# A change to a kernel

A Trainium2 kernel in raw Bass. Each change is traced through the code before it is run; then its result is given, and at the end why.

## The inputs

From the reference program:

~~~python
kernel_name = 'mk_vit_tower_d4_tok_img1024_r4_1d1927'
~~~

The reference program's inputs, by name, type and shape:

~~~text
x: float32 [16, 3, 96, 96]
L0_tok_cls_token: float32 [1, 1, 256]
L0_tok_cls_pos_embedding: float32 [1, 1, 256]
L0_tok_ln1_g: float32 [768]
L0_tok_ln1_b: float32 [768]
L0_tok_W: float32 [768, 256]
L0_tok_bias: float32 [256]
L0_tok_ln2_g: float32 [256]
L0_tok_ln2_b: float32 [256]
L0_attn_Wq: float32 [256, 256]
L0_attn_bq: float32 [256]
L0_attn_Wk: float32 [256, 256]
L0_attn_bk: float32 [256]
L0_attn_Wv: float32 [256, 256]
L0_attn_bv: float32 [256]
L0_attn_Wo: float32 [256, 256]
L0_attn_bo: float32 [256]
L0_attn_Weq: float32 [256, 256]
L0_attn_beq: float32 [256]
L0_attn_Wek: float32 [256, 256]
L0_attn_bek: float32 [256]
L0_attn_amp_w: float32 [16, 256]
L0_attn_amp_b: float32 [16]
L0_attn_ph_w: float32 [16, 256]
L0_attn_ph_b: float32 [16]
L0_attn_mix_w: float32 [16, 16, 16]
L0_attn_mix_b: float32 [16, 16]
L0_attn_ln_g: float32 [256]
L0_attn_ln_b: float32 [256]
L0_ffn_router_weight: float32 [16, 256]
L0_ffn_router_bias: float32 [16]
L0_ffn_gate_up_proj: float32 [16, 256, 512]
L0_ffn_gate_up_bias: float32 [16, 512]
L0_ffn_down_proj: float32 [16, 256, 256]
L0_ffn_down_bias: float32 [16, 256]
L1_attn_wq: float32 [2, 256, 128]
L1_attn_wk: float32 [2, 256, 128]
L1_attn_wv: float32 [2, 256, 128]
L1_attn_wo: float32 [2, 128, 256]
L1_ffn_Wr: float32 [256, 8]
L1_ffn_W1: float32 [8, 256, 352]
L1_ffn_W2: float32 [8, 256, 352]
L1_ffn_W3: float32 [8, 352, 256]
L2_attn_Wq: float32 [256, 256]
L2_attn_bq: float32 [256]
L2_attn_Wk: float32 [256, 256]
L2_attn_bk: float32 [256]
L2_attn_Wv: float32 [256, 256]
L2_attn_bv: float32 [256]
L2_attn_Wo: float32 [256, 256]
L2_attn_bo: float32 [256]
L2_ffn_w_ln1: float32 [256]
L2_ffn_w_ln2: float32 [256]
L2_ffn_W_kvd: float32 [256, 64]
L2_ffn_W_qd: float32 [256, 64]
L2_ffn_W_ku: float32 [64, 128]
L2_ffn_W_qu: float32 [64, 128]
L2_ffn_W_vu: float32 [64, 256]
L2_ffn_W_ropeq: float32 [64, 128]
L2_ffn_W_ropek: float32 [256, 128]
L2_ffn_W_o: float32 [256, 256]
L2_ffn_Wg_s: float32 [256, 256]
L2_ffn_Wu_s: float32 [256, 256]
L2_ffn_Wd_s: float32 [256, 256]
L2_ffn_Wg_r: float32 [7, 256, 256]
L2_ffn_Wu_r: float32 [7, 256, 256]
L2_ffn_Wd_r: float32 [7, 256, 256]
L2_ffn_W_router: float32 [256, 7]
L2_ffn_routing_bias: float32 [7]
L3_attn_in_proj_weight: float32 [768, 256]
L3_attn_in_proj_bias: float32 [768]
L3_attn_out_proj_weight: float32 [256, 256]
L3_attn_out_proj_bias: float32 [256]
L3_ffn_router_w: float32 [8, 256]
L3_ffn_w1: float32 [8, 256, 1024]
L3_ffn_w2: float32 [8, 1024, 256]
~~~

## The kernel

This version passes the check below. Parts that the changes do not touch are left out, as marked.

~~~python
from contextlib import ExitStack
import numpy as np
import concourse.bass as bass
from concourse import mybir
F32 = mybir.dt.float32
F32R = mybir.dt.float32r
U32 = mybir.dt.uint32
ALU = mybir.AluOpType
ACT = mybir.ActivationFunctionType
AX = mybir.AxisListType
P = 128
IMAGES, SEQ, D = 16, 37, 256
# ... lines 13 to 20 left out
KT = D // P
# ... lines 22 to 31 left out
L2_E = 8
# ... lines 33 to 42 left out
WEIGHTS = {
# ... lines 44 to 48 left out
    "mla": [("mla_lat", KT * P), ("mla_q", D), ("mla_qrot", D), ("mla_k_lat", D), ("mla_k", KT * D),
            ("mla_krot", KT * D), ("mla_v", D), ("mla_o", KT * D), ("mla_router", KT * 8)],
    "l3": [(n, KT * D) for n in ("l3_q", "l3_k", "l3_v", "l3_o")] + [("l3_router", KT * L3_E)],
# ... lines 52 to 57 left out
for layer in ("l1", "l3"):
    WEIGHT_AT.update({n: (FIRST_COLS + at, width) for n, (at, width) in offsets(WEIGHTS[layer])[0].items()})
WEIGHT_ROOM = FIRST_COLS + max(offsets(WEIGHTS[layer])[1] for layer in ("l1", "l3"))
COL_AT, COL_COLS = offsets([
    ("ln1_g", PK), ("ln1_b", PK), ("l0_bq", 2), ("l0_bk", 2), ("l0_beq", 2), ("l0_bek", 2), ("l0_bv", 2),
    ("l2_bq", 2), ("l2_bk", 2), ("w_ln1", 2), ("w_ln2", 2), ("l3_bq", 2), ("l3_bk", 2)])
ROW_AT, ROW_COLS = offsets([
    ("cls", D), ("cls_pos", D), ("ln2_g", D), ("ln2_b", D), ("tok_b", D), ("l0_bv", D), ("l0_bo", D),
    ("l0_ln_g", D), ("l0_ln_b", D), ("l0_mixb", 2 * D), ("l0_ampphb", 2 * HEADS), ("l0_rb", L0_E),
    ("l2_bv", D), ("l2_bo", D), ("mla_rb", 8), ("l3_bv", D), ("l3_bo", D)])
# ... lines 68 to 76 left out
def constants():
# ... lines 78 to 103 left out
    c["cos1"] = np.concatenate([np.cos(rad), np.cos(rad)], 1).T.astype(f)
    c["sin1"] = np.concatenate([-np.sin(rad), np.sin(rad)], 1).T.astype(f)
    inv = (f(1.0) / np.power(f(10000.0), np.arange(0, 8, 2, dtype=f) / f(8))).astype(f)
    ang = (j.astype(f)[:, None] * inv[None]).astype(f)
    cos8, sin8 = np.concatenate([np.cos(ang)] * 2, 1), np.concatenate([-np.sin(ang), np.sin(ang)], 1)
    head_cos = np.concatenate([np.ones((SEQ, 8)), cos8], 1)
    head_sin = np.concatenate([np.zeros((SEQ, 8)), sin8], 1)
# ... lines 111 to 115 left out
    pe = np.concatenate([np.sin(xa), np.cos(xa), np.sin(ya), np.cos(ya)], 1).astype(f)
# ... lines 117 to 128 left out
    c["in_halves"] = np.tile(np.concatenate([np.arange(HCH), np.full(2 * HCH - CHUNK, -1), np.arange(HCH, CHUNK)]).astype(f)[None], (P, 1))
# ... lines 130 to 141 left out
    return np.concatenate([c[n].reshape(P, -1) for n in CONST_AT], 1).astype(f)
# ... lines 143 to 145 left out
def ordered(eng, sem, start=0):
# ... lines 147 to 169 left out
def build(nc, a, out):
    with ExitStack() as ctx:
        names = set()
        retired = []
        def sb(name, shape, dt=F32, where=ctx):
            return where.enter_context(nc.sbuf_tensor(name, shape, dt))
        def sem(name, where=None):
            assert name not in names
            names.add(name)
            if where is None:
                return ctx.enter_context(nc.semaphore(name))
            retired.append(nc.alloc_semaphore(name))
            return retired[-1]
# ... lines 183 to 192 left out
        xn = sb("xn", [P, TILES, D])
# ... lines 194 to 196 left out
        def weight(name, k=KT):
            at, width = WEIGHT_AT[name]
            return w_sb[:, at:at + width].rearrange("p (k n) -> p k n", k=k)
# ... lines 200 to 202 left out
        def row(name, n=None):
            at, width = ROW_AT[name]
            return row_sb[:, at:at + (n or width)]
# ... lines 206 to 334 left out
        l0_width, l3_width = 3 * KT * D, 4096
        expert_w = []
        s_w = [sem("expert_w0"), sem("expert_w1")]
        fetched = [0, 0]
        def fetch(sp, name, width, e, u):
            sp.dma_start(expert_w[0][:, u, 0:width], a[name][bass.ds(e, 1), :, :].rearrange("e p n -> p (e n)"))\
                .then_inc(s_w[u], 16)
        def tokens():
            with ExitStack() as st:
# ... lines 344 to 355 left out
                vector, gpsimd, tensor, scalar = norm_parts(h, xn, follow=values_of("l0", value_terms("l0_v")))
                ON_ACT = 4
                tok_w = weight("tok_w", PK)
# ... lines 359 to 369 left out
                with nc.Block() as block:
# ... lines 371 to 414 left out
                    def _(pool):
# ... lines 416 to 431 left out
                        pool.tensor_tensor(row("cls"), row("cls"), row("cls_pos"), ALU.add).then_inc(s_cls, 1)
# ... lines 433 to 490 left out
                    def _(dve):
# ... lines 492 to 494 left out
                        def fix(t):
                            if t == 0:
                                dve.wait_ge(s_cls, 1)
                            link(dve.tensor_scalar(fixed[:, t, :], row("ln2_b"), const("is_patch")[:, t:t + 1], None,
                                                   ALU.mult))
                            dve.scalar_tensor_tensor(out=fixed[:, t, :], in0=row("cls"), scalar=const("is_cls")[:, t:t + 1],
                                                     in1=fixed[:, t, :], op0=ALU.mult, op1=ALU.add).then_inc(s_fix, 1)
                        def first(g):
# ... lines 503 to 512 left out
                            for t in range(t0, t1):
                                signal(dve.scalar_tensor_tensor(out=h[:, t, :], in0=z[t], scalar=mv2[:, t, 0:1],
                                                                in1=row("ln2_g"), op0=ALU.subtract, op1=ALU.mult))
# ... lines 516 to 575 left out
        def attend(tag, placed, later, ctx_fm, q_fm, k_fm, eq_fm=None, ek_fm=None, mask=None, mask_op=None, scale=1.0, then=None):
# ... lines 577 to 584 left out
            with ExitStack() as st:
# ... lines 586 to 606 left out
                with nc.Block() as block:
                    @block.sync
                    def _(sp):
                        place(sp, later)
                        if then is not None:
                            then(sp)
# ... lines 613 to 755 left out
        def project(tag, layer, jobs, v_terms, v_bias=None, v_tm=None, pads=(), between=None, prepare=None, then=None, layers=(), made=True):
# ... lines 757 to 765 left out
            with ExitStack() as st:
# ... lines 767 to 775 left out
                with nc.Block() as block:
# ... lines 777 to 804 left out
                    def _(dve):
# ... lines 806 to 828 left out
                        for i, ((_, _, dst, bias, _, _), half) in enumerate(units):
# ... lines 830 to 846 left out
                            elif slot % 2:
                                dve.wait_ge(s_unit, i + 1)
                                dst, src = dst[:, c0:c0 + HALF], ps[:, slot, 0:HALF]
                                if bias is None:
                                    dve.tensor_copy(dst, src).then_inc(s_free[slot], 1)
                                else:
                                    dve.tensor_scalar(dst, src, bias, None, ALU.add).then_inc(s_free[slot], 1)
                            other_stage("dve", dve, i)
                    @block.scalar
                    def _(act):
                        if not rot:
                            for i, ((_, _, dst, bias, _, _), half) in enumerate(units):
                                slot, c0 = i % slots, half * HALF
                                if slot % 2 == 0:
                                    act.wait_ge(s_unit, i + 1)
                                    act.activation(dst[:, c0:c0 + HALF], ps[:, slot, 0:HALF], ACT.Identity,
                                                   bias=0.0 if bias is None else bias).then_inc(s_free[slot], 1)
# ... lines 864 to 889 left out
                    def _(sp):
# ... lines 891 to 896 left out
                        if then is not None:
                            then(sp)
                        for name in layers:
                            load(sp, name)
        def plain(w_name, dst, bias=None):
            w = weight(w_name)
            return [([(w[:, k, m * P:(m + 1) * P], x_fm[:, k, :]) for k in range(KT)], None, dst[:, m, :],
                     None if bias is None else col(bias, m), None, None) for m in range(KT)]
        def value_terms(w_name):
            return [(weight(w_name)[:, k, :], x_fm[:, k, :]) for k in range(KT)]
        def project_out(tag, ctx_fm, w_name, bias, target, norm_args, affine=None, to=None):
            two = affine is not None or to is not None
            vector, gpsimd, tensor, scalar = norm_parts(*norm_args)
            with ExitStack() as st:
                s_mm, s_add, s_bias, s_var, s_rstd, s_off = (
                    sem(f"{tag}_{n}", st) for n in ("omm", "oadd", "obias", "ovar", "orstd", "ooff"))
                with nc.Block() as block:
                    @block.tensor
                    def _(pe):
                        for t in range(TILES):
                            for k in range(KT):
                                mm = pe.matmul(ps[:, 4 + t // 2, (t % 2) * D:(t % 2 + 1) * D],
                                               ctx_fm[:, k, t * P:(t + 1) * P],
                                               weight(w_name)[:, k, :], start=(k == 0), stop=(k == KT - 1))
# ... lines 921 to 929 left out
                    def _(pool):
                        if bias is not None:
                            for t in range(TILES):
                                pool.tensor_tensor(target[:, t, :], target[:, t, :], bias, ALU.add)\
# ... lines 934 to 943 left out
                    def _(dve):
                        link, signal, wait, count = ordered(dve, s_add)
                        def value(t):
                            if bias is not None:
# ... lines 948 to 978 left out
        def mix_values(st, v_fm, v_tm):
# ... lines 980 to 991 left out
            def tensor(pe, i):
                if i == 3:
                    for t in range(TILES):
                        for k in range(KT):
                            mm = pe.matmul(ps[:, 4, t * 32:(t + 1) * 32], x_fm[:, k, t * P:(t + 1) * P],
                                           weight("l0_ampph")[:, k, :], start=(k == 0), stop=(k == KT - 1))
                    mm.then_inc(s_ap, 1)
                t = i - FIRST
                if 0 <= t < TILES:
                    if t >= 3:
                        pe.wait_ge(s_sup, t - 2)
                    for k in range(KT):
                        mm = pe.matmul(ps[:, 5 + t % 3, k * D:(k + 1) * D], v_fm[:, k, t * P:(t + 1) * P],
                                       weight("l0_mix")[:, k, :], start=True, stop=True)
# ... lines 1006 to 1014 left out
            def vector(dve, i):
                if i == 3:
# ... lines 1017 to 1019 left out
                    link(dve.tensor_tensor(
                        ap_[:, :, :], ps[:, 4, 0:TILES * 32].rearrange("p (t n) -> p t n", t=TILES),
                        spread(row("l0_ampphb"), "p (a n) -> p a n", [P, TILES, 32], a=1), ALU.add))
# ... lines 1023 to 1033 left out
                if 0 <= t < TILES:
# ... lines 1035 to 1039 left out
                    link(dve.tensor_tensor(bank, bank, row("l0_mixb"), ALU.add))
# ... lines 1041 to 1182 left out
                        sp.dma_start(v_bd[q * S:(q + 1) * S, b0:b1, :, q, 0:HD].rearrange("p b k d -> p (b k) d"),
                                     src[:, b0:b1, :, q, :].rearrange("s b k d -> s (b k) d"))\
                            .then_inc(s_placed[part], 16)
            return v_bd, s_clear, s_placed, clear, place, {"dve": clear_piece}, s_clear_v
        def attend_across(placed, ctx_fm, q_fm, k_fm, scale):
            groups, S = L3_GROUPS, IMAGES
            tag = "l3a"
            ON_POOL, AT_FIRST = 3, 2
            v_bd, s_clear, s_placed, _, place, _, s_clear_v = placed
            with ExitStack() as st:
                q_st = sb(f"{tag}_q_st", [P, 2, KT, 4, 32], where=st)
                k_bd = sb(f"{tag}_k_bd", [P, 2, 4, KT, HPT, S], where=st)
                shifted = sb(f"{tag}_shifted", [P, 2, HEADS, S], where=st)
                top = sb(f"{tag}_top", [P, 2, HEADS], where=st)
                probs = sb(f"{tag}_probs", [P, 2, HEADS * S], where=st)
                p_fm = sb(f"{tag}_p_fm", [P, 2, KT, P], where=st)
                recip = sb(f"{tag}_recip", [P, 2, HEADS], where=st)
                ctx_tm = sb(f"{tag}_ctx_tm", [P, 2, HEADS, HD], where=st)
                s_stage, s_kbd, s_kbd_v, s_scores, s_shift, s_probs, s_pt, s_pfm, s_av, s_ctx, \
                    s_ct, s_ctfm, s_soft, s_norm, s_zero = (sem(f"{tag}_{n}", st) for n in (
                        "stage", "kbd", "kbd_v", "scores", "shift", "probs", "pt", "pfm", "av",
                        "ctx", "ct", "ctfm", "soft", "norm", "zero"))
                def positions(fm, g, n=4):
                    cols = fm[:, :, bass.ds(g * 4, TOKENS)]
                    return cols.rearrange("p k (s b) -> p k b s", b=SEQ)[:, :, 0:n, :]
                hm = spread(const("headmask"), "p (a h o) -> p a h o", [P, KT, HPT, S], a=1, o=1)
                def block_diagonal(eng, n, u, c):
                    src = k_fm[:, :, bass.ds(n * 4 + c, TOKENS)]
                    src = src.rearrange("p k (s b) -> p k b s", b=SEQ)[:, :, 0:1, :]
                    return eng.tensor_tensor(k_bd[:, u, c, :, :, :], src.broadcast_to([P, KT, HPT, S]), hm, ALU.mult)
                with nc.Block() as block:
# ... lines 1214 to 1219 stand in the diff
                            if not has(n):
                                return
                            if has(n - 2):
                                pool.wait_ge(s_scores, n - 1)
                            for c in range(AT_FIRST if isinstance(n, int) and n == 0 else ON_POOL):
                                block_diagonal(pool, n, u, c).then_inc(s_kbd, 1)
                        pipeline(pool, groups, 0, step)
                    @block.scalar
                    def _(act):
                        act.preload_act_table(ACT.Exp)
                        act.sem_inc(s_ctfm, 1)
                        def stage(n, u):
                            act.activation(q_st[:, u, :, :, 0:S], positions(q_fm, n), ACT.Copy).then_inc(s_stage, 1)
                        def step(n, u, r, has):
                            if isinstance(n, int) and n == 0:
                                act.wait_ge(s_zero, 2)
                                stage(0, 0)
                            if has(n - 1):
                                act.wait_ge(s_pt, n)
                                act.activation(p_fm[:, 1 - u, :, :].rearrange("p k r -> p (k r)"),
                                               ps[:, 4, 0:KT * P], ACT.Copy).then_inc(s_pfm, 1)
                            if has(n) and has(n + 1):
                                if has(n - 1):
                                    act.wait_ge(s_scores, n)
                                stage(n + 1, 1 - u)
                            if has(n - 2):
                                act.wait_ge(s_ct, n - 1)
                                real = 4 if not isinstance(n, int) or n - 2 < groups - 1 else SEQ - 4 * (groups - 1)
                                src = ps[:, 7, 0:KT * P].rearrange("p (k c s) -> p k c s", k=KT, c=4)
                                act.activation(positions(ctx_fm, n - 2, real), src[:, :, 0:real, 0:S],
                                               ACT.Copy).then_inc(s_ctfm, 1)
# ... lines 1251 to 1365 left out
        def tiled_experts(tag, w_in, E, top, widths, router, bias=None, clipped=False, down_b=None,
                          dense=None, source=None, then=None, after=None):
            NT = (TOKENS * top + E * (P - 1)) // P
            RING, ROWS, YS = 4, 4, 3
            S, first = (0, 0) if dense is None else (TILES, 1)
            source = xn if source is None else source
            MT, H = len(widths), sum(widths)
            bias_at = 2 * KT * H
# ... lines 1374 to 1381 left out
            with ExitStack() as st:
# ... lines 1383 to 1395 left out
                if dense is None:
                    down_w, s_dw, down_ready = sb(f"{tag}_down_w", [P, E, MT * D], where=st), sem(f"{tag}_dw", st), 16
                else:
                    dense_w, s_dense, dense_ready, down_w, s_dw, down_ready, residual, x_scale = dense
# ... lines 1400 to 1448 left out
                vector, gpsimd, tensor, scalar = norm_parts(h, xn, follow=values_of(after, value_terms(f"{after}_v")))
                RW = router.shape[2]
                x_steps = 1 if dense is None else KT
# ... lines 1452 to 1460 left out
                with nc.Block() as block:
                    @block.sync
                    def _(sp):
                        sp.dma_start(x_dram.rearrange("(t p) d -> p t d", p=P), source[:, :, :]).then_inc(s_xd, 16)
                        if dense is None:
# ... lines 1466 to 1483 left out
                        if then is not None:
                            then(sp)
                    @block.gpsimd
                    def _(pool):
# ... lines 1488 to 1502 left out
                        if dense is not None:
# ... lines 1504 to 1525 left out
                    def _(pe):
# ... lines 1527 to 1537 left out
                        def list_rows():
                            pe.wait_ge(s_marks, 1 + top if dense is None else 2)
# ... lines 1540 to 1573 left out
                        if dense is None:
# ... lines 1575 to 1585 left out
                        for n in range(S + NT + 1):
                            r = n - S
                            if n < S:
                                w_n, x_n = dense_w, x_fm[:, :, n * P:(n + 1) * P]
# ... lines 1590 to 1594 left out
                            if r < NT:
                                for which, s_made in ((0, s_gate), (1, s_up)):
# ... lines 1597 to 1601 left out
                                    for m in range(MT):
                                        for k in range(KT):
                                            c = (which * KT + k) * H + m * P
# ... lines 1605 to 1616 left out
                            if n >= 1:
# ... lines 1618 to 1621 left out
                                for m in range(MT):
                                    if e < S:
                                        own = dense_w[:, width + m * D:width + (m + 1) * D]
# ... lines 1625 to 1646 left out
                    def _(act):
                        for i, table in enumerate(("before", "ones")):
                            act.activation(tables[:, i, :], const(table), ACT.Copy).then_inc(s_tables, 1)
                        if dense is not None:
# ... lines 1651 to 1658 left out
                        act.activation(probs[:, :, :], probs[:, :, :], ACT.Exp if dense is None else ACT.Sigmoid)\
                            .then_inc(s_exp, 1)
                        act.preload_act_table(ACT.Silu)
                        def copy_x(n):
# ... lines 1663 to 1665 left out
                            if dense is None:
# ... lines 1667 to 1672 left out
                        if dense is None:
                            copy_x(0)
                        for n in range(S + NT + 1):
# ... lines 1676 to 1678 left out
                            if n < NT and clipped:
# ... lines 1680 to 1685 left out
                                for m in range(MT):
                                    c = bias_at + MT + m
                                    act.activation(up_sb[:, n % 2, m * P:(m + 1) * P], ps[:, 1, m * P:(m + 1) * P],
                                                   ACT.Identity, bias=ring[:, n % RING, c:c + 1]).then_inc(s_upb, 1)
# ... lines 1690 to 1716 left out
                    def _(dve):
                        link, signal, wait, _ = ordered(dve, s_chain)
                        red3 = spread(red[:, :], "p (t o) -> p t o", [P, TILES, E], o=1)
                        score = lg[:, :, :] if dense is None else probs[:, :, :]
# ... lines 1721 to 1723 left out
                        if bias is None:
                            link(dve.tensor_copy(score, logits))
                        else:
                            link(dve.tensor_tensor(score, logits, spread(bias, "p (a e) -> p a e", [P, TILES, E], a=1),
# ... lines 1728 to 1732 left out
                        def shares():
                            if dense is None:
# ... lines 1735 to 1745 left out
                            if dense is not None:
# ... lines 1747 to 1762 left out
                        def hidden_dense(n):
                            if dense is not None:
# ... lines 1765 to 1809 left out
                        if dense is not None:
# ... lines 1811 to 1856 left out
                        if dense is None:
# ... lines 1858 to 1933 left out
        def column_experts(tag, held, w_in, E, top, H, R, gu_by, dn_by, after, ahead=(), bias=None, dense=None, source=None,
# ... lines 1935 to 1939 left out
            S, first = (0, 0) if dense is None else (TILES, 1)
            N = S + NS
            source = xn if source is None else source
            x_steps = 1 if dense is None else KT
            MT = -(-H // P)
            joint = 2 * H <= 512
            GU = 2 * KT * H
# ... lines 1947 to 1951 left out
            with ExitStack() as st:
# ... lines 1953 to 1982 left out
                own_gu = sb(f"{tag}_own_gu", [P, G - 1, 2, GU], where=st)
                own_dn = sb(f"{tag}_own_dn", [P, G - 1, MT * D], where=st)
                xg_tm = row_sb[:, YS * D:(YS + ROWS) * D].rearrange("p (u d) -> p u d", d=D)
                xg_fm = const("pe")[:, 0:2 * KT * P].rearrange("p (u k r) -> p u k r", u=2, k=KT)
                gate_sb = sb(f"{tag}_gate_sb", [P, 2, H], where=st)
                hid = const("pe")[:, 2 * KT * P:2 * (KT + MT) * P].rearrange("p (u r) -> p u r", u=2)
                hid_fm = row_sb[:, (YS + ROWS) * D:(YS + ROWS) * D + 2 * MT * P].rearrange("p (u r) -> p u r", u=2)
                if S:
                    dense_w, s_dense, dense_ready, residual, x_scale = dense
                    y_dense = sb(f"{tag}_y_dense", [P, S, D], where=st)
                    s_fold, s_base = sem(f"{tag}_fold", st), sem(f"{tag}_base", st)
                y_tm = row_sb[:, 0:YS * D].rearrange("p (u d) -> p u d", d=D)
                back = w_all[:, :, :].rearrange("p e n -> p (e n)")[:, 0:top * TILES * D]\
                    .rearrange("p (i t d) -> p i t d", i=top, t=TILES)
                (s_chain, s_raw, s_exp, s_tables, s_zero, s_pad, s_chosen, s_cnt, s_expert, s_in, s_marks,
                 s_hits, s_sums, s_rows, s_to, s_xd) = (
                    sem(f"{tag}_r{n}", st) for n in ("chain", "raw", "exp", "tables", "zero", "pad", "chosen", "cnt",
                                                     "expert", "in", "marks", "hits", "sums", "rows", "to", "xd"))
                s_xt, s_xfm, s_gate, s_up, s_silu, s_hid, s_ht, s_hfm, s_down, s_ytm, s_diag, s_sum = (
                    sem(f"{tag}_{n}", st) for n in ("xt", "xfm", "gate", "up", "silu", "hid", "ht", "hfm", "down", "ytm",
                                                    "diag", "sum"))
                s_gu = [None] + [[sem(f"{tag}_gu{c}_{u}", st) for u in range(2)] for c in range(1, G)]
                s_dn = [None] + [sem(f"{tag}_dn{c}", st) for c in range(1, G)]
                s_x = [sem(f"{tag}_x{u}", st) for u in range(ROWS)]
                s_y = [sem(f"{tag}_y{u}", st) for u in range(YS)]
                s_back = [sem(f"{tag}_back{t}", st) for t in range(TILES)]
                vector, gpsimd, tensor, scalar = norm_parts(h, xn, follow=values_of(after, value_terms(f"{after}_v")))
                real = [P if t < TILES - 1 else LAST for t in range(TILES)]
                pairs = [(i, t) for i in range(top) for t in range(TILES)]
                unit = {"dve": 1, "act": 1, "pool": 1, "sp": 16}
                mine = {who: ([c + 1 for c, w in enumerate(gu_by) if w == who],
# ... lines 2014 to 2023 stand in the diff
                def gate_at(n):
                    return made_at(n, 0)[:, 0:H]
                def up_at(n):
                    return made_at(n, 0)[:, H:] if joint else made_at(n, 1)
                def held_by(eng, n, c):
                    return eng.value_load(tile_e[n * G + c:n * G + c + 1, 0:1], min_val=0, max_val=E - 1)
                def whole(e, c0, c1):
                    return w_all[:, bass.ds(e, 1), c0:c1].rearrange("p e n -> p (e n)")
                def bring_back(eng, tiles):
                    for u in range(YS):
                        eng.wait_ge(s_y[u], 16 * len(range(u, NS, YS)))
                    src = y_rows[NS * P:, :].rearrange("(i t p) d -> p i t d", i=top, p=P)
                    for t in tiles:
                        eng.dma_start(back[0:real[t], :, t, :], src[0:real[t], :, t, :]).then_inc(s_back[t], 16)
                with nc.Block() as block:
                    @block.sync
                    def _(sp):
                        sp.dma_start(x_dram.rearrange("(t p) d -> p t d", p=P), source[:, :, :]).then_inc(s_xd, 16)
                        for name in ahead:
                            load(sp, name)
                        sp.wait_ge(s_expert, 1)
                        for n in range(NS if mine["sp"][0] else 0):
                            if n >= 2:
                                sp.wait_ge(s_up, S + n - 1)
                            for c in mine["sp"][0]:
                                e = held_by(sp, n, c)
                                sp.dma_start(own_gu[:, c - 1, n % 2, :],
                                             a[w_in][bass.ds(e + first, 1), :, 0:GU].rearrange("e p n -> p (e n)"))\
                                    .then_inc(s_gu[c][n % 2], 16)
                        bring_back(sp, range(0, TILES, 2))
                    @block.gpsimd
                    def _(pool):
                        pool.memset((chosen[:, TILES, :] if CE == E else chosen[:, :, :]).bitcast(F32), 0.0).then_inc(s_zero, 1)
                        if MT * P > H:
                            pool.memset(hid[:, :, H:], 0.0).then_inc(s_pad, 1)
# ... lines 2059 to 2089 left out
                    def _(pe):
# ... lines 2091 to 2109 left out
                        def turn(n):
                            pe.wait_ge(s_x[n % ROWS], 16 * (n // ROWS + 1))
                            for k in range(KT):
                                mm = pe.transpose(ps[:, x_bank, (n % 2) * D + k * P:(n % 2) * D + (k + 1) * P],
# ... lines 2114 to 2127 left out
                        for n in range(N + 2):
                            r = n - S
                            if n < N:
                                if r >= 0:
                                    whose.append(held_by(pe, r, 0))
# ... lines 2133 to 2135 left out
                                for which, (_, wide, s_made, s_free) in enumerate(parts):
# ... lines 2137 to 2139 left out
                                    for k in range(KT):
                                        c0 = (which * KT + k) * wide
                                        if r < 0:
                                            mm = pe.matmul(to, x_fm[:, k, n * P:(n + 1) * P], dense_w[:, c0:c0 + wide],
# ... lines 2144 to 2154 left out
                            if 0 <= n - 1 < N:
# ... lines 2156 to 2159 left out
                                elif MT * P > H:
                                    pe.wait_ge(s_pad, 1)
                                for m in range(MT):
                                    mm = pe.transpose(ps[:, h_bank, m * P:(m + 1) * P], hid[:, e % 2, m * P:(m + 1) * P],
# ... lines 2164 to 2167 left out
                            if n >= 2:
# ... lines 2169 to 2175 left out
                                for m in range(MT):
                                    if e < S:
                                        mm = pe.matmul(ps[:, y_bank + e % 2, 0:D], hid_fm[:, e % 2, m * P:(m + 1) * P],
                                                       dense_w[:, GU + m * D:GU + (m + 1) * D],
                                                       start=(m == 0), stop=(m == MT - 1))
                                    for c in range(0 if e < S else G):
                                        mm = pe.matmul(ps[c * R:(c + 1) * R, y_bank + e % 2, 0:D],
# ... lines 2183 to 2203 left out
                    def _(act):
# ... lines 2205 to 2217 left out
                        def copy_x(n):
# ... lines 2219 to 2221 left out
                            src = ps[:, x_bank, (n % 2) * D:(n % 2 + 1) * D]
# ... lines 2223 to 2230 left out
                        for n in range(N + 2):
# ... lines 2232 to 2237 left out
                            if 0 <= n - 1 < N:
# ... lines 2239 to 2242 left out
                                act.activation(hid_fm[:, e % 2, :], ps[:, h_bank, 0:MT * P], ACT.Copy).then_inc(s_hfm, 1)
                            if 0 < r + 1 < NS:
                                copy_x(r + 1)
                            if n >= 2:
                                e = n - 2
                                act.wait_ge(s_down, e + 1)
                                if e < S:
                                    act.activation(y_dense[:, e, :], ps[:, y_bank + e % 2, 0:D], ACT.Copy).then_inc(s_ytm, 1)
                                else:
# ... lines 2252 to 2254 left out
                                    act.activation(y_tm[:, u, :], ps[:, y_bank + e % 2, 0:D], ACT.Copy).then_inc(s_ytm, 1)
# ... lines 2256 to 2270 left out
                    def _(dve):
# ... lines 2272 to 2277 left out
                        if bias is None:
                            link(dve.tensor_copy(score, logits))
                        else:
                            link(dve.tensor_tensor(score, logits, spread(bias, "p (a e) -> p a e", [P, TILES, E], a=1),
# ... lines 2282 to 2285 left out
                        def hidden(n):
# ... lines 2287 to 2290 left out
                            dve.tensor_tensor(hid[:, n % 2, 0:H], up_at(n), gate_sb[:, n % 2, :], ALU.mult).then_inc(s_hid, 1)
# ... lines 2292 to 2359 left out
                        experts = {}
                        def copy_gu(n):
                            for c in mine["dve"][0]:
                                experts[n, c] = held_by(dve, n, c)
                                dve.tensor_copy(own_gu[:, c - 1, n % 2, :], whole(experts[n, c], 0, GU))\
                                    .then_inc(s_gu[c][n % 2], 1)
                        def copy_dn(n):
                            for c in mine["dve"][1]:
                                if n >= 1:
                                    dve.wait_ge(s_down, S + n)
                                whose = experts[n, c] if (n, c) in experts else held_by(dve, n, c)
# ... lines 2371 to 2419 left out
        def chunked_experts():
# ... lines 2421 to 2423 left out
            base = list(fetched)
            width = KT * L3_FF + L3_FF // P * D
            MT = L3_FF // P
# ... lines 2427 to 2431 left out
            with ExitStack() as st:
# ... lines 2433 to 2469 left out
                def w_slot(n):
                    slot, turn = n % RING, n // RING
                    if slot < 2:
                        return expert_w[0][:, slot, :], s_w[slot], (base[slot] + turn + 1) * 16
# ... lines 2474 to 2484 left out
                with nc.Block() as block:
                    @block.sync
                    def _(sp):
# ... lines 2488 to 2490 left out
                        sp.dma_start(x_dram.rearrange("(t p) d -> p t d", p=P), xn[:, :, :]).then_inc(s_xd, 16)
# ... lines 2492 to 2594 left out
                    def _(dve):
# ... lines 2596 to 2599 left out
                        rank = ranks("l3", st, link, signal, dve, lg[:, :, :], E)
# ... lines 2601 to 2690 left out
                    def _(pool):
                        pool.memset(chosen[:, TILES, :].bitcast(F32), 0.0).then_inc(s_zero, 1)
                        pool.wait_ge(s_in, 1)
                        wide = [P, top, TILES, E]
                        whose = spread(const("token_no").rearrange("p (t i) -> p t i", i=2)[:, :, 0],
                                       "p (a t o) -> p a t o", wide, a=1, o=1)
                        which = spread(const("slot_no")[:, 0:top], "p (i a o) -> p i a o", wide, a=1, o=1)
                        marks_5 = marks[:, :, :, :].rearrange("p (i t) c n -> p i t c n", i=top)
                        in_4 = in_chunk[:, :, :].rearrange("p (i t) n -> p i t n", i=top)
                        for c, what in enumerate((whose, which)):
                            pool.tensor_tensor(marks_5[:, :, :, c, :], in_4, what, ALU.mult).then_inc(s_marks, 1)
                        pool.wait_ge(s_xd, 16)
                        def bring(n):
                            for q in range(2):
                                if n == 0:
                                    pool.wait_ge(s_rows, q + 1)
                                pool.indirect_dma_start(
                                    xp_tm[:, n % ROWS, q, :], None, x_dram,
                                    bass.IndirectOffsetOnAxis(ap=rows_u[:, 0, q, n:n + 1], axis=0))\
                                    .then_inc(s_x[n % ROWS], 16)
                        for n in range(ROWS):
                            bring(n)
                        pool.wait_ge(s_to, 2)
                        for n in range(E + 2):
                            if n + ROWS < E:
                                pool.wait_ge(s_xt, n + 1)
                                bring(n + ROWS)
                            if n >= 2:
                                e = n - 2
                                pool.wait_ge(s_ytm, e + 1)
                                for q in range(2):
# ... lines 2722 to 2737 stand in the diff
        tokens()
        with ExitStack() as st:
            q_fm, eq_fm, ek_fm = (sb(f"l0_{n}", [P, KT, Q_COLS], where=st) for n in ("q_fm", "eq_fm", "ek_fm"))
            k_fm = sb("l0_k_fm", [P, KT, PADDED], where=st)
            placed = placed_values("l0a", st)
            with ExitStack() as st2:
                v_fm = sb("l0_v_fm", [P, KT, PADDED], where=st2)
                v_tm = sb("l0_v_tm", [P, TILES, D], where=st2)
                mixing = mix_values(st2, v_fm, v_tm)
                project("l0p", "l0", plain("l0_v", v_fm, "l0_bv") + plain("l0_q", q_fm, "l0_bq")
                        + plain("l0_k", k_fm, "l0_bk") + plain("l0_eq", eq_fm, "l0_beq")
                        + plain("l0_ek", ek_fm, "l0_bek"), value_terms("l0_v"), row("l0_bv"), v_tm,
                        pads=(q_fm[:, :, TOKENS:], eq_fm[:, :, TOKENS:], ek_fm[:, :, TOKENS:], v_fm[:, :, TOKENS:]), between=mixing,
                        prepare=placed[3])
            ctx_fm = sb("l0_ctx_fm", [P, KT, PADDED], where=st)
            attend("l0a", placed, range(HEADS), ctx_fm, q_fm, k_fm, eq_fm, ek_fm, mask=const("decay"), scale=0.25)
            project_out("l0o", ctx_fm, "l0_o", row("l0_bo"), xn, (h, xn, False, None, logits_of(weight("l0_router"))), affine=(row("l0_ln_g"), row("l0_ln_b")))
        at = WEIGHT_AT["l0_down_b"][0]
        tiled_experts("l0e", "l0_experts", L0_E, L0_TOP, (P, P), weight("l0_router"), row("l0_rb"), clipped=True,
                      down_b=w_sb[0:L0_E, at:at + D], after="l1")
        recycle()
        with ExitStack() as st1:
            l1_w = sb("l1_w", [P, L1_E, 2 * KT * L1_HID + L1_PAD // P * D], where=st1)
            s_l1w = sem("l1_w", st1)
            def bring_l1(sp):
                by_image(sp, v_img, 1, (s_vimg,), ((0, IMAGES),))
                sp.dma_start(l1_w[:, :, :], a["l1_experts"].rearrange("e p n -> p e n")).then_inc(s_l1w, 16)
            with ExitStack() as st:
                q_fm, k_fm, ctx_fm = (sb(f"l1_{n}", [P, KT, PADDED], where=st) for n in ("q_fm", "k_fm", "ctx_fm"))
                jobs = []
                for w, dst in (("l1_q", q_fm), ("l1_k", k_fm)):
                    for terms, _, d, _, _, _ in plain(w, dst):
                        jobs.append((terms, "swap", d, None, const("cos1"), const("sin1")))
                v_img, s_vimg = sb("l1_v_img", [P, IMAGES, D], where=st), sem("l1_vimg", st)
                project("l1p", "l1", jobs, value_terms("l1_v"), pads=(q_fm[:, :, TOKENS:], ctx_fm[:, :, TOKENS:]),
                        then=bring_l1)
                attend_wide((v_img, s_vimg), ctx_fm, q_fm, k_fm, 1.0 / P)
                project_out("l1o", ctx_fm, "l1_o", None, h, (h, xn, False, None, logits_of(weight("l1_router"))))
# ... lines 2776 to 2783 stand in the diff
            k_fm, ctx_fm = (sb(f"l2_{n}", [P, KT, PADDED], where=st) for n in ("k_fm", "ctx_fm"))
            placed = placed_values("l2a", st)
            project("l2p", "l2", plain("l2_q", q_fm, "l2_bq") + plain("l2_k", k_fm, "l2_bk"), value_terms("l2_v"),
# ... lines 2787 to 2793 stand in the diff
            q_fm = sb("mla_q_fm", [P, KT, Q_COLS], where=st)
            k_fm, ctx_fm = (sb(f"mla_{n}", [P, KT, PADDED], where=st) for n in ("k_fm", "ctx_fm"))
            placed = placed_values("mlaa", st)
            latents("mlal", lat)
            one = {n: weight(f"mla_{n}", 1)[:, 0, :] for n in ("q", "qrot", "k_lat", "v")}
            jobs = []
            for m in range(KT):
                f = slice(m * P, (m + 1) * P)
                jobs.append(([(one["q"][:, f], lat)], [(one["qrot"][:, f], lat)], q_fm[:, m, :], None,
                             const("cos2"), const("sin2")))
                jobs.append(([(one["k_lat"][:, f], lat)] + [(weight("mla_k")[:, k, f], x_fm[:, k, :]) for k in range(KT)],
                             [(weight("mla_krot")[:, k, f], x_fm[:, k, :]) for k in range(KT)], k_fm[:, m, :], None,
                             const("cos2"), const("sin2")))
            project("mlap", "mla", jobs, [(one["v"], lat)], pads=(q_fm[:, :, TOKENS:],), prepare=placed[3], made=False,
# ... lines 2808 to 2819 stand in the diff
            placed = placed_across(st)
            project("l3p", "l3", plain("l3_q", q_fm, "l3_bq") + plain("l3_k", k_fm, "l3_bk"), value_terms("l3_v"),
                    row("l3_bv"), pads=(q_fm[:, :, TOKENS:], k_fm[:, :, TOKENS:], ctx_fm[:, :, TOKENS:]),
                    prepare=placed[3], then=lambda sp: placed[4](sp, (0,)), between=placed[5])
            attend_across(placed, ctx_fm, q_fm, k_fm, 0.25)
            project_out("l3o", ctx_fm, "l3_o", row("l3_bo"), h, (h, xn, False, None, logits_of(weight("l3_router"))))
        chunked_experts()
def rows_of(w):
    w = np.asarray(w)
    return np.ascontiguousarray(w.reshape(-1, P, w.shape[1]).transpose(1, 0, 2)).reshape(P, -1)
def by_quads(w):
    w = np.asarray(w)
    return w.reshape(*w.shape[:-1], 2, 2, 4 * HD).swapaxes(-3, -2).reshape(w.shape)
def under(w, above=0, total=P):
    out = np.zeros((total, w.shape[1]), w.dtype)
    out[above:above + w.shape[0]] = w
    return out
def layout(i):
    z = np.float32
    x = np.asarray(i["x"]).reshape(IMAGES, CHANNELS, GRID, PATCH, GRID, PATCH).transpose(0, 2, 4, 3, 5, 1)
    patches = np.zeros((PADDED, PATCH_DIM), z)
    for b in range(IMAGES):
        patches[b * SEQ + 1:(b + 1) * SEQ] = x[b].reshape(GRID * GRID, PATCH_DIM)
    w = {"tok_w": rows_of(i["L0_tok_W"])}
    for n, k in (("q", "Wq"), ("k", "Wk"), ("v", "Wv"), ("eq", "Weq"), ("ek", "Wek"), ("o", "Wo")):
        m = i[f"L0_attn_{k}"].T
        w[f"l0_{n}"] = rows_of(m if n in ("v", "o") else by_quads(m))
    mix = np.zeros((D, 2, P), z)
    for hd in range(HEADS):
        m = i["L0_attn_mix_w"][hd].T
        c = (hd % HPT) * HD
        mix[hd * HD:(hd + 1) * HD, 0, c:c + HD] = m
        mix[hd * HD:(hd + 1) * HD, 1, c:c + HD] = np.roll(m, 1, axis=1)
    w["l0_mix"] = rows_of(mix.reshape(D, 2 * P))
    w["l0_ampph"] = rows_of(np.concatenate([i["L0_attn_amp_w"].T, i["L0_attn_ph_w"].T], 1))
    w["l0_router"] = rows_of(i["L0_ffn_router_weight"].T)
    w["l0_down_b"] = under(i["L0_ffn_down_bias"])
    for n, k in (("q", "wq"), ("k", "wk"), ("v", "wv")):
        m = i[f"L1_attn_{k}"]
# ... lines 2859 to 2864 left out
    w["mla_lat"] = rows_of(np.concatenate([i["L2_ffn_W_qd"], i["L2_ffn_W_kvd"]], 1))
    half_swap = np.concatenate([np.arange(4, 8), np.arange(4)])
# ... lines 2867 to 2882 left out
    w["mla_router"] = rows_of(np.concatenate([i["L2_ffn_W_router"], np.zeros((D, 1), z)], 1))
# ... lines 2884 to 2889 left out
    weights = np.concatenate([w[n] for n in WEIGHT_FROM], 1)
# ... lines 2891 to 2894 left out
        c[f"l0_{n}"] = cols(by_quads(i[f"L0_attn_{n}"]))
    c["l0_bv"] = cols(i["L0_attn_bv"])
    for n in ("bq", "bk"):
        c[f"l2_{n}"] = cols(by_quads(i[f"L2_attn_{n}"]))
    c["w_ln1"], c["w_ln2"] = cols(i["L2_ffn_w_ln1"]), cols(i["L2_ffn_w_ln2"])
    c["l3_bq"], c["l3_bk"] = cols(ipb[:, 0].reshape(-1)), cols(ipb[:, 1].reshape(-1))
    mb = i["L0_attn_mix_b"]
    mixb = np.stack([mb.reshape(2, P), np.roll(mb, 1, axis=1).reshape(2, P)], 1)
    r = {"cls": i["L0_tok_cls_token"], "cls_pos": i["L0_tok_cls_pos_embedding"], "tok_b": i["L0_tok_bias"],
         "ln2_g": i["L0_tok_ln2_g"], "ln2_b": i["L0_tok_ln2_b"], "l0_bv": i["L0_attn_bv"],
         "l0_bo": i["L0_attn_bo"], "l0_ln_g": i["L0_attn_ln_g"], "l0_ln_b": i["L0_attn_ln_b"], "l0_mixb": mixb,
         "l0_ampphb": np.concatenate([i["L0_attn_amp_b"], i["L0_attn_ph_b"]]), "l0_rb": i["L0_ffn_router_bias"],
         "l2_bv": i["L2_attn_bv"], "l2_bo": i["L2_attn_bo"],
         "mla_rb": np.concatenate([i["L2_ffn_routing_bias"], np.zeros(1, z)]), "l3_bv": ipb[:, 2],
         "l3_bo": i["L3_attn_out_proj_bias"]}
    def experts(*parts):
        return np.ascontiguousarray(np.concatenate(
            [p.reshape(p.shape[0], -1, P, p.shape[2]).transpose(0, 2, 1, 3).reshape(p.shape[0], P, -1)
             for p in parts], 2))
    gu = i["L0_ffn_gate_up_proj"]
    pad_in = ((0, 0), (0, L1_PAD - L1_HID), (0, 0))
    def with_shared(shared, routed):
        return np.concatenate([i[f"L2_ffn_{shared}"][None], i[f"L2_ffn_{routed}"]], 0)
    return {
        "patches": tiled(patches), "weights": weights,
        "patches_fm": patches.reshape(TILES, P, PK, P).transpose(3, 0, 2, 1).reshape(P, -1),
        "cols": np.concatenate([c[n] for n in COL_AT], 1),
        "rows": np.concatenate([np.asarray(r[n]).reshape(1, -1) for n in ROW_AT], 1),
        "consts": constants(),
        "l0_experts": np.concatenate([
            experts(gu[:, :, :D], gu[:, :, D:]),
# ... lines 2926 to 2932 stand in the diff
    import concourse.bacc as bacc
    from concourse.bass_utils import run_bass_kernel_spmd
    nc = bacc.Bacc("TRN2", target_bir_lowering=False, num_devices=1)
    arrays, aps = {}, {}
    for name, v in layout({k: np.asarray(v) for k, v in inputs.items()}).items():
        arrays[f"in_{name}"] = np.ascontiguousarray(v)
        aps[name] = nc.dram_tensor(f"in_{name}", v.shape, mybir.dt.from_np(v.dtype), kind="ExternalInput").ap()
    out = nc.dram_tensor("out_dram", (TOKENS, D), F32, kind="ExternalOutput").ap()
    build(nc, aps, out)
    r = run_bass_kernel_spmd(nc, [arrays], core_ids=[0])
    return r.results[0]["out_dram"].reshape(IMAGES, SEQ, D)
~~~

## The check

Each version is built for the chip and then run in the instruction-level simulator with its race detector on. The run must end, and the outputs must be finite and agree with the reference within bounds. A version can fail by a data race, a semaphore race, a deadlock, NaN or inf, wrong values, a read of memory that it has not written, or a refusal by the build. The simulator fills memory that was never written with NaN and refuses most reads of bytes that still belong to an earlier tile.

## Change 1, to the kernel above

~~~diff
--- before.py
+++ after.py
@@ -1214,6 +1214,7 @@
                     @block.sync
                     def _(sp):
                         place(sp, (1, 2))
+                        fetch_l3(sp)
                     @block.gpsimd
                     def _(pool):
                         def step(n, u, r, has):
@@ -2014,10 +2015,10 @@
                               [c + 1 for c, w in enumerate(dn_by) if w == who]) for who in unit}
                 if joint:
                     parts = [(0, 2 * H, s_up, s_hid)]
-                    x_bank, h_bank, y_bank, steps_k = 2, 3, 4, 2 * H
+                    x_bank, h_bank, y_bank = 2, 3, 4
                 else:
                     parts = [(0, H, s_gate, s_silu), (1, H, s_up, s_hid)]
-                    x_bank, h_bank, y_bank, steps_k = 4, 5, 6, H
+                    x_bank, h_bank, y_bank = 4, 5, 6
                 s_gated = parts[0][2]
                 def made_at(n, which):
                     return ps[:, len(parts) * (n % 2) + which, 0:parts[which][1]]
@@ -2722,16 +2723,8 @@
                                     pool.indirect_dma_start(
                                         y_dram, bass.IndirectOffsetOnAxis(ap=rows_u[:, 1, q, e:e + 1], axis=0),
                                         y_tm[:, e % 2, q, :], None).then_inc(s_y[e % 2], 16)
-        down_at, down_width = 2 * KT * D, KT * D
-        dense_w, down_l2 = [], []
         def hold_expert_w():
             expert_w.append(sb("expert_w", [P, 2, 4096]))
-            dense_w.append(expert_w[0][:, 0, 0:l0_width])
-            down_l2.append(expert_w[0][:, 1, 0:(L2_E - 1) * down_width].rearrange("p (e n) -> p e n", n=down_width))
-        def fetch_l2(sp):
-            sp.dma_start(dense_w[0], a["l2_experts"][0, :, :]).then_inc(s_w[0], 16)
-            sp.dma_start(down_l2[0], a["l2_experts"][1:, :, down_at:l0_width].rearrange("e p n -> p e n"))\
-                .then_inc(s_w[1], 16)
         def fetch_l3(sp):
             for u in range(2):
                 fetch(sp, "l3_experts", l3_width, u, u)
@@ -2776,8 +2769,10 @@
             column_experts("l1e", (l1_w, s_l1w, 16), "l1_experts", L1_E, 2, L1_HID, 32, ('dve', 'dve', 'sp'), ('dve', 'dve', 'act'), after="l2",
                            ahead=("l2", "mla"), diag_in=w_sb[:, FIRST_COLS:])
         recycle()
-        hold_expert_w()
         st0 = ExitStack()
+        l2_w, s_l2w = sb("l2_w", [P, L2_E, 3 * KT * D], where=st0), sem("l2_w", st0)
+        def bring_l2(sp):
+            sp.dma_start(l2_w[:, :, :], a["l2_experts"].rearrange("e p n -> p e n")).then_inc(s_l2w, 16)
         x0n = sb("mla_x0n", [P, TILES, D], where=st0)
         with ExitStack() as st:
             q_fm = sb("l2_q_fm", [P, KT, Q_COLS], where=st)
@@ -2787,7 +2782,7 @@
                     row("l2_bv"), pads=(q_fm[:, :, TOKENS:],), prepare=placed[3],
                     then=lambda sp: placed[4](sp, range(6)), layers=("l3",))
             attend("l2a", placed, range(6, HEADS), ctx_fm, q_fm, k_fm, mask=const("sparse"), mask_op=ALU.mult, scale=0.25,
-                   then=fetch_l2)
+                   then=bring_l2)
             project_out("l2o", ctx_fm, "l2_o", row("l2_bo"), h, (xn, x0n, True, "w_ln1", latents_of(weight("mla_lat"))), to=xn)
         with ExitStack() as st:
             lat = sb("mla_lat_fm", [P, PADDED], where=st)
@@ -2808,12 +2803,12 @@
                     then=lambda sp: placed[4](sp, range(HPT)))
             attend("mlaa", placed, range(HPT, HEADS), ctx_fm, q_fm, k_fm, mask=const("causal"), mask_op=ALU.add, scale=0.25)
             project_out("mlao", ctx_fm, "mla_o", None, xn, (xn, x0n, True, "w_ln2", logits_of(weight("mla_router"))))
-        tiled_experts("l2e", "l2_experts", L2_E - 1, 2, (P, P), weight("mla_router"), row("mla_rb", L2_E - 1),
-                      dense=(dense_w[0], s_w[0], 16, down_l2[0], s_w[1], 16, xn, "w_ln2"), source=x0n, then=fetch_l3, after="l3")
-        fetched[0] += 1
-        fetched[1] += 1
+        column_experts("l2e", (l2_w[:, 1:, :], s_l2w, 16), "l2_experts", L2_E - 1, 2, D, 32, ("dve", "dve", "sp"),
+                       ("dve", "dve", "act"), after="l3", bias=row("mla_rb", L2_E - 1),
+                       dense=(l2_w[:, 0, :], s_l2w, 16, xn, "w_ln2"), source=x0n)
         st0.close()
         recycle()
+        hold_expert_w()
         with ExitStack() as st:
             q_fm = sb("l3_q_fm", [P, KT, Q_COLS], where=st)
             k_fm, ctx_fm = (sb(f"l3_{n}", [P, KT, PADDED], where=st) for n in ("k_fm", "ctx_fm"))
@@ -2926,7 +2921,8 @@
             i["L0_ffn_gate_up_bias"].reshape(L0_E, L0_BIASES, P).transpose(0, 2, 1),
             experts(i["L0_ffn_down_proj"])], 2),
         "l1_experts": experts(i["L1_ffn_W2"], i["L1_ffn_W1"], np.pad(i["L1_ffn_W3"], pad_in)),
-        "l2_experts": experts(with_shared("Wg_s", "Wg_r"), with_shared("Wu_s", "Wu_r"), with_shared("Wd_s", "Wd_r")),
+        "l2_experts": experts(np.concatenate([with_shared("Wg_s", "Wg_r"), with_shared("Wu_s", "Wu_r")], 2),
+                              with_shared("Wd_s", "Wd_r")),
         "l3_experts": experts(i["L3_ffn_w1"], i["L3_ffn_w2"]),
     }
 def kernel(**inputs):
~~~

### Trace

1. The hunks, in order.
 - `attend_across`, sync: `fetch_l3(sp)` after `place(sp, (1, 2))`. It touches `expert_w` and `s_w[0..1]`.
 - `column_experts`: the name `steps_k` goes from both branches. Banks stay 2/3/4 (joint) and 4/5/6.
 - `dense_w`, `down_l2`, `down_at`, `fetch_l2` go; `hold_expert_w` only allocates [128, 2, 4096].
 - Before L2: `l2_w` [128, 8, 1536] and semaphore `l2_w` under `st0`; `bring_l2` loads all eight experts.
 - `attend("l2a")`: `then=bring_l2`.
 - L2 experts: `tiled_experts` becomes `column_experts` with E=7, top=2, H=256, R=32 and a dense expert. The `fetched` increments go. `hold_expert_w()` moves after `st0.close(); recycle()`.
 - `layout`: gate and up are joined on axis 2 before `experts`.

2. Do the operands match the signature? `held` receives `(l2_w[:, 1:, :], s_l2w, 16)`. The unpack `dense_w, s_dense, dense_ready, residual, x_scale = dense` has five names and the call gives `(l2_w[:, 0, :], s_l2w, 16, xn, "w_ln2")`, five values. `gu_by` and `dn_by` have three entries, matching G-1=3 with R=32. `diag_in` is not passed; its default is in omitted lines.

3. Which path does H=256 take? `joint = 2 * H <= 512` gives 512 <= 512, true. `parts = [(0, 2 * H, s_up, s_hid)]`, so `made_at` is `ps[:, n % 2, 0:512]`: 512 fp32 = 2048 bytes, exactly one bank. Banks: made 0 and 1, x 2, h 3, y 4 and 5. The x transposes use (n % 2)*256 up to 512 columns; h uses MT*P = 256. Each fits, and the five roles have disjoint banks.

4. Does the new layout suit joint? The PE reads `c0 = (which * KT + k) * wide` with which=0 and wide=512: k=0 starts at 0, k=1 at 512. `np.concatenate([Wg, Wu], 2)` is [8, 256, 512], and `experts` puts k outermost within a partition: k0 gate 0..255, up 256..511; k1 512..1023. `gate_at` takes `[:, 0:H]` and `up_at` takes `[:, H:]`. The order agrees. Down starts at GU = 2*2*256 = 1024 and holds MT*D = 512, total 1536 = `3 * KT * D`. The old layout would have been wrong here; this hunk supplies the required one.

5. Expert numbering. `w_all` starts at expert 1 of `l2_w`, so routed e=0..6 reads slice rows 0..6. The SP path reads DRAM `bass.ds(e + first, 1)` with first=1 under dense, so 1..7 of 8. Both name the same expert, in bounds.

6. Who writes `l2_w` before its first read? `bring_l2` increments `s_l2w` by 16 once, in `attend("l2a")` on SP. The DMA moves [128, 8, 1536] on both sides. Both tuples ask for 16. The PE and DVE wait lines for it are omitted. The semaphore is created after the preceding `recycle()`, and no other `recycle()` is printed before `st0.close()`, so it keeps 16 through mla and l2e.

7. Slot reuse with S=5. For `own_gu` slot n % 2, SP waits `s_up >= S + n - 1`: at n=2 that is 6, meaning dense 0..4 and routed 0 are done. That is the last reader of slot 0; n=3 asks 7, routed 1, and the same holds to the end. `copy_dn` has one slot and waits `s_down >= S + n`: n=1 asks 6, routed 0 finished. The S offset is present in each printed wait, so the dense tiles do not satisfy them early.

8. Does `hid` or a row alias break? `xg_fm` takes `const("pe")` columns 0..511, `hid` 512..1023; r = 256. MT*P = 256 = H, so the pad memset and `pe.wait_ge(s_pad, 1)` are both skipped together. `row_sb`: YS and ROWS are defined in omitted lines; with the 3 and 4 of `tiled_experts` the use ends at 7*256 + 512 = 2304 columns. Is `mla_rb` hit? Nine rows of 256 are 2304, `l0_mixb` 512, and `l0_ampphb`, `l0_rb` and `l2_bv`/`l2_bo` come before `mla_rb`. `mla_rb`, `l3_bv` and `l3_bo` lie above, untouched, and l2e needs less here than an L1 with a larger MT.

9. `back` overlays `w_all` columns 0..2559 (2*5*256), routed experts 0 and part of 1. Could a copy or matmul still read them? `bring_back` first waits for every `s_y[u]` total, `16 * len(range(u, NS, YS))`. A landed scatter of tile n needs its `y_tm`, hence its down matmul and the weight copies feeding it. Dense weight `l2_w[:, 0, :]` is outside `back`. The overlay is ordered.

10. E=7 is odd while the logits were made with the 8-wide `mla_router`. Is the stride 7 or 8? The `logits` line is omitted. The printed `CE == E else chosen[:, :, :]` shows a width distinct from E exists and is zeroed whole; the stride itself is not settled.

11. Router banks against dense tiles. Dense matmuls go to banks 0 and 1 from n=0. Where the logits and count matmuls live, and the waits before them, are in omitted lines. TensorE writes complete in issue order, but a VectorE read of the same bank needs a semaphore, as the Trainium skill's PSUM page states. This stays the least visible point.

12. x scaling. `x_steps` is KT under dense, and `x_scale="w_ln2"` is passed; `source=x0n` goes to `x_dram`, while dense tiles read `x_fm`. These are the same source and scale that the old call gave.

13. `expert_w` in L3. `hold_expert_w()` runs after `st0.close()` and before `attend_across`, so `expert_w[0]` exists when `fetch_l3` runs; `fetch_l3` is bound before the call. The two DMAs write 4096 columns each and bring `s_w[0]`, `s_w[1]` to 16. With both `fetched` increments gone, `base` is [0, 0] and `w_slot` waits `(0 + 0 + 1) * 16` = 16. The old count would have been 32 after two fetches. Consistent. The bytes formerly belonged to `l2_w` or `x0n`, whose readers ended in an earlier Block. On SP the fetch sits behind `place` and delays nothing needed by the attention.

14. `steps_k`: any use would be in omitted lines; none is printed.

15. Space. `l2_w` is 8*1536*4 = 49152 bytes against 32768 for `expert_w`: 16 KiB more through L2 and mla. In l2e, `own_gu` is 3*2*1024*4 = 24576, `own_dn` 6144, `gate_sb` 2048, `y_dense` 5*256*4 = 5120. The full total cannot be formed. L1 keeps `l1_w` live through its own attention and experts, with larger H, since its separate W2/W1 parts imply the non-joint path.

16. Semaphore names carry the tag `l2e`, and `l2_w` parallels `l1_w`. Lists are fresh; no printed duplicate appears.

17. Weighing. No printed line yields a fault. The riskiest new access is the joint gate/up read of `l2_w`, closed by `c0 = (which * KT + k) * wide` with the joined layout. What remains open is the omitted dense and router code of `column_experts`, then space. The forecast is a pass, with a race or wrong values in unseen dense code as the main alternatives.

Verdict before the run: it passes the check (chance of passing: 70 in 100).

### Result

The version passed the check. It also gave the right result on a Trainium2 chip.

## Why change 1 passed

A near version deadlocked:

~~~text
DeadlockException: Deadlock detected!
simulate(): machine quiescent with 18 timeline(s) still parked — deadlock:
  core 0 I-13033: parked on SemWait { wait: SyncWait { sync_type: semaphore, id: 184, ant_name: Some("l3c_down"), wait_mode: sem_ge_imm, wait_value: Some(2), wait_reg: None }, receive_overhead_ns: 0 }
  core 0 I-13129: parked on SemWait { wait: SyncWait { sync_type: semaphore, id: 117, ant_name: Some("expert_w0"), wait_mode: sem_ge_imm, wait_value: Some(32), wait_reg: None }, receive_overhead_ns: 12 }
[cut]
~~~

From that version to this one:

~~~diff
--- before.py
+++ after.py
@@ -2818,6 +2818,4 @@
                     prepare=placed[3], then=lambda sp: placed[4](sp, (0,)), between=placed[5])
             attend_across(placed, ctx_fm, q_fm, k_fm, 0.25)
-            fetched[0] += 1
-            fetched[1] += 1
             project_out("l3o", ctx_fm, "l3_o", row("l3_bo"), h, (h, xn, False, None, logits_of(weight("l3_router"))))
         chunked_experts()
~~~

The place that could most easily have broken is the count that layer 3 waits for on the expert-weight semaphores.

`fetch_l3` issues one DMA per slot, and each does `.then_inc(s_w[u], 16)`. The removed `fetch_l2` had also put 16 on `s_w[0]` and on `s_w[1]`, so the old kernel needed `fetched[0] += 1` and `fetched[1] += 1`: its first wait was (1 + 0 + 1) * 16 = 32, met by two loads. Here `bring_l2` counts on `s_l2w` instead. Both increments are gone, so `base = list(fetched)` is [0, 0] and `(base[slot] + turn + 1) * 16` gives 16 for turn 0, exactly what `fetch_l3` delivers.

The near version kept the two increments, after `attend_across`. Its base was 1, so the first use of slot 0 waited for 32 while one load had brought 16. That is the message's `expert_w0` wait with `wait_value: Some(32)` (I-13129). I-13033, on `l3c_down` at 2, is likely the refill of a slot, which needs expert work that never starts; the message does not name that pair.

The deciding rule comes from the code: `fetched` must equal the loads already counted on `s_w` before the `fetch_l3` loads.

The trace in hindsight. The forecast was right. Step 13 decided it: one fetch per slot, `base` at [0, 0], a wait of 16, against 32 in the old kernel; this is the count the near version got wrong. Step 3 slips in a count: it speaks of five roles with disjoint banks but lists four (made, x, h and y) over six banks; its conclusion, that no two of them share a bank, stands. Step 17 names the joint gate/up layout as the riskiest access, which step 4 closes.

Steps 8 (the values of YS and ROWS), 10 (the router stride), 11 (the logits banks) and 15 (the full space total) rest on left-out lines; the pass settles space for this version in the build, and values and order in the simulator, and the chip run gave the right result.

To carry over. When a change moves one load off a semaphore shared by several phases, recount every increment left on it and the base from which later waits are computed, here `fetched` against the DMAs on `s_w`.
